# A change to a kernel

A Trainium2 kernel in raw Bass. Each change is traced through the code before it is run; then its result is given, and at the end why.

## The inputs

From the reference program:

~~~python
kernel_name = 'mk_gnn_resnorm_d4_gnn_r16_b71bc1'
~~~

The reference program's inputs, by name, type and shape:

~~~text
x: float32 [6250, 128]
src: int32 [106250]
dst: int32 [106250]
L0_gnn_lin_w: float32 [128, 128]
L0_gnn_lin_b: float32 [128]
L0_gnn_weight: float32 [3, 128, 128]
L0_gnn_w_ih: float32 [384, 128]
L0_gnn_w_hh: float32 [384, 128]
L0_gnn_b_ih: float32 [384]
L0_gnn_b_hh: float32 [384]
L1_gnn_hyperedge_weight: float32 [6250]
L1_gnn_W: float32 [128, 128]
L1_gnn_b: float32 [128]
L1_gnn_gamma: float32 [128]
L1_gnn_beta: float32 [128]
L2_gnn_kernel: float32 [128, 128]
L2_gnn_kernel1: float32 [128, 128]
L2_gnn_kernel2: float32 [128, 128]
L2_gnn_gamma: float32 [128]
L2_gnn_beta: float32 [128]
L3_gnn_We1: float32 [256, 128]
L3_gnn_be1: float32 [128]
L3_gnn_We2: float32 [128, 128]
L3_gnn_be2: float32 [128]
L3_gnn_Wn1: float32 [256, 128]
L3_gnn_bn1: float32 [128]
L3_gnn_Wn2: float32 [128, 128]
L3_gnn_bn2: float32 [128]
~~~

## The kernel

This version passes the check below. Parts that the changes do not touch are left out, as marked.

~~~python
import math
from contextlib import ExitStack
import concourse.bass as bass
from concourse import mybir
F32 = mybir.dt.float32
F32R = mybir.dt.float32r
F16 = mybir.dt.float16
BF16 = mybir.dt.bfloat16
I32 = mybir.dt.int32
I16 = mybir.dt.int16
U8 = mybir.dt.uint8
ALU = mybir.AluOpType
ACT = mybir.ActivationFunctionType
AX_X = mybir.AxisListType.X
P = 128
N = 6250
E = 106250
NB = (N + P - 1) // P
NBP = 52
NP = NBP * P
CB = 2
CN = CB * P
NODE_ITERS = NP // (2 * CN)
NC = 2 * NODE_ITERS
EC = 832
# ... lines 26 to 31 left out
W = 132
# ... lines 33 to 38 left out
ST = 250
# ... lines 40 to 44 left out
EXT = NB * P
EXT_BLOCKS = NBP - NB
assert (E - 1) // RUN <= NP - EXT
GROUPS = 13
GW = NP // GROUPS
KT = 4
TURNS = NBP // KT
TW = KT * GW
# ... lines 53 to 55 left out
RING = 4
SL = 8
SLW = EC // SL
SLE = P * SLW
SHIFTS = 12
TRIES = HALO // SHIFTS
BACK = [min(SLW, HALO - d * SLW) for d in range(-(-HALO // SLW))]
# ... lines 63 to 68 stand in the diff
for reach in (10, 11, 12):
    PIECES.append(-(-(E * GW * reach // N + (0 if reach == 12 else 256)) // P) - KEPT * SLW - sum(PIECES))
# ... lines 71 to 75 left out
FIRST_ORDER = list(range(GROUPS - 2)) + [GROUPS - 1]
FIRST_LAST = GROUPS - 2
EXT_FROM = len(FIRST_ORDER) * TURNS
LAST_FROM = EXT_FROM + len(FIRST_ORDER)
# ... lines 80 to 90 stand in the diff
        self.sem, self.base = sem, base
def wait(eng, sem, value):
    if isinstance(value, int) and value <= 0:
        return
    if isinstance(sem, Count):
        eng.wait_ge(sem.sem, value + sem.base)
    else:
        eng.wait_ge(sem, value)
def turns(eng, count, body, peeled=1):
    for i in range(peeled):
        body(i)
    with eng.Fori(peeled, count) as i:
        body(i)
def gnn(nc, d):
    ctx = ExitStack()
    with ctx:
        def sb(name, shape, dt=F32):
            return ctx.enter_context(nc.sbuf_tensor(name, shape, dt))
        def sem(name):
            return ctx.enter_context(nc.semaphore(name))
        def dram(name, shape, dt=F32):
            return nc.dram_tensor(name, shape, dt, kind="Internal").ap()
# ... lines 113 to 118 left out
        acc = sb("acc", [P, NBP * W])
        stage_r, stage = sb_as("stage", "stage_r", [P, NBP * W])
        tiles_r, big = sb_as("big", "tiles_r", [P, 2 * NP])
# ... lines 122 to 134 left out
        ident = sb("ident", [P, P])
        ident_h = sb("ident_h", [P, P], BF16)
        ident_c = sb("ident_c", [P, P], F16)
        degree = sb("degree", [P, TURNS + 1, NBP])
        ones = sb("ones", [P, P])
        iota = sb("iota", [P, P])
        lower = sb("lower", [P, P])
        sel_blocks = sb("sel_blocks", [P, P])
        step_down = sb("step_down", [P, P])
# ... lines 144 to 150 stand in the diff
        bmv = sb("bmv", [P, 2])
        st6 = sb("st6", [P, 2, CB, 6])
        row0 = sb("row0", [1, P])
        ext_f = sb("ext_f", [P, 40 + 3 * SL])
        ext_i = sb("ext_i", [P, 24 + 2 * SL], I32)
# ... lines 156 to 161 left out
        ps = ctx.enter_context(nc.psum_tensor("ps", [P, 8, 512], F32))
        acc_nm = acc[:, :].rearrange("p (b w) -> p b w", w=W)
        stage_nm = stage[:, :].rearrange("p (b w) -> p b w", w=W)
        stage_rows = stage[:, 0:NP].rearrange("p (b f) -> p b f", f=P)
# ... lines 166 to 172 stand in the diff
        w_e2 = w_late[:, 5 * P:6 * P]
        w_n1 = w_late[:, 6 * P:8 * P]
# ... lines 175 to 189 left out
        tail = NP + 14 * CN
# ... lines 191 to 208 left out
        first = edge_a[7][:, 0:EC]
# ... lines 210 to 235 left out
        zeros_h = rows_flat.bitcast(F16)[:, 0:TW]
        zeros_b = rows_flat.bitcast(BF16)[:, 0:GW]
        tile32 = [big[:, s * TW:(s + 1) * TW] for s in range(3)] + [rows_flat[:, 0:TW]]
        tile_r = [tiles_r[:, s * TW:(s + 1) * TW] for s in range(3)] + [rows_r[:, 0:TW]]
        raw_on = [onehot_flat.bitcast(F16)[:, s * TW:(s + 1) * TW] for s in range(2)]
# ... lines 241 to 254 stand in the diff
        adj_t = dram("adj_t", (CELLS + P * EC, 1), F16)
        adj_s = dram("adj_s", (CELLS, 1), F16)
        ext_node = dram("ext_node", (DX + SL * P, 1), I32)
        table = dram("table", (NP, P))
        degree_row = dram("degree_row", (NP, 1))
        stage_end = sem("stage_end")
# ... lines 261 to 265 left out
        tile_landed = [sem(f"tile_landed{s}") for s in range(RING)]
        rows_opened = sem("rows_opened")
        made = {}
        def S(name):
            if name not in made:
                made[name] = sem(name)
            return made[name]
# ... lines 273 to 297 stand in the diff
            return bass.ds(c * CB, CB)
        LIN_B, B_R, B_Z, B_IN, B_HN, HY_B, HY_G, HY_BE, AT_G, AT_BE, N1_B, SCALE, SHIFT = range(13)
# ... lines 300 to 307 left out
        def tile_blocks(eng, c, which="block"):
# ... lines 309 to 320 left out
        def groups_before(p):
            return GROUPS * p + (len(FIRST_ORDER) if p else 0)
# ... lines 323 to 328 left out
        def matrix(eng, p, body):
            before = turns_before(p)
            body(0, GROUPS - 1, before, 0)
            def groups_of(i):
                for n in range(LOOPED):
                    body(1 + n, LOOPED * i + n, before + TURNS * (1 + n), i)
            turns(eng, (GROUPS - 1) // LOOPED, groups_of)
        STEP = LOOPED * TURNS
        def lower_of(p):
            return lower_rows if p < GRU_LAYERS else lower_late_rows
        def raw_tile(p, s):
            return (raw_att if MODES[p] == "att" else raw_big)[s]
        def matrix_sp(p, sp):
            tiles = (adj_t if p < 4 else adj_s)[0:CELLS, :].rearrange("(r c) a -> r (c a)", c=ROW)
            def body(n, g, first_turn, i):
                for t in range(TURNS):
# ... lines 345 to 354 stand in the diff
        def landed(eng, first_turn, t, i, step=STEP):
            turn = first_turn + t
            eng.wait_ge(tile_landed[turn % RING], 16 * (turn // RING + 1) + 16 * (step // RING) * i)
        ALL, HEAD, REST = (0, KT), (0, 1), (1, KT)
        def first_sp(sp):
            tiles = adj_t[0:CELLS, :].rearrange("(r c) a -> r (c a)", c=ROW)
            def load(turn, g, t, blocks):
                wait(sp, S("cast_act"), turn - RING + 1)
                wait(sp, S("turned"), turn - RING + 1)
                span = slice(blocks[0] * GW, blocks[1] * GW)
                sp.dma_start(raw_tile(0, turn % RING)[:, span], tiles[g * P:(g + 1) * P, t * TW:(t + 1) * TW][:, span]
                             ).then_inc(tile_landed[turn % RING], 16)
            sp.wait_ge(S("need_ready"), 1)
            def group_there(g):
                sp.wait_ge(S("slab_done"), sp.value_load(need[0:1, g:g + 1], min_val=1, max_val=len(UNITS)))
            for n, g in enumerate(FIRST_ORDER):
                group_there(g)
                for t in range(TURNS):
                    load(TURNS * n + t, g, t, ALL if t < TURNS - 1 else HEAD)
            sp.wait_ge(S("at_ext"), 16 * EXT_BLOCKS)
            for n, g in enumerate(FIRST_ORDER):
                load(EXT_FROM + n, g, TURNS - 1, REST)
            group_there(FIRST_LAST)
            for t in range(TURNS):
                load(LAST_FROM + t, FIRST_LAST, t, ALL)
            for s in range(RING):
                sp.wait_ge(turned_stored[s], 16 * -(-(FIRST_TURNS - s) // RING))
        def first_act(act):
            def cast(turn, more, blocks):
                wait(act, S("tile_used"), turn - RING + 1 + more)
# ... lines 385 to 393 left out
            def body(n, g, before, first_turn, i):
# ... lines 395 to 443 left out
                    last.then_inc(S("tile_used"), 1)
# ... lines 445 to 457 left out
                last.then_inc(S("tile_used"), 1)
# ... lines 459 to 466 left out
        def first_dve(dve):
            def turned_out(turn, more, stored_more, g, t, blocks):
# ... lines 469 to 472 left out
                for j in range(KT):
                    last = nc.vector.tensor_scalar(turned[turn % RING][:, j, of, :].rearrange("p m c -> p (m c)"),
                                                   flips[turn % 2][:, j, of, :].rearrange("p m c -> p (m c)"),
                                                   1.0, None, ALU.mult, ALU.add,
                                                   accum_out=degree[:, t, bass.ds(g * KT + j, 1)])
                last.then_inc(S("cast_dve"), 1)
            def group_out(n, g, used):
                dve.wait_ge(S("tile_used"), used)
                nc.vector.tensor_copy(acc[:, bass.ds(g * GW, GW)], psum_fm(0, n)).then_inc(S("group_out"), 1)
            def body(n, g, before, first_turn, i):
# ... lines 483 to 487 left out
                dve.wait_ge(S("tile_used"), turn + 1 + LOOPED * i)
# ... lines 489 to 499 left out
            dve.wait_ge(S("tile_used"), EXT_FROM)
            nc.vector.tensor_copy(ext_cut, psum_fm(0, len(FIRST_ORDER) - 1)[:, P:P + DX]).then_inc(S("ext_cut"), 1)
# ... lines 502 to 505 left out
            g = FIRST_LAST
# ... lines 507 to 512 stand in the diff
                    turn, s = first_turn + t + STEP * i, (first_turn + t) % RING
                    wait(act, S("tile_used"), turn - RING + 1)
                    act.sem_inc(S("act_held"), 1)
                    for m in range(KT):
                        if n == 0 and KT * t + m == NB:
                            act.wait_ge(S("ext_kept"), p + 1)
                        nc.scalar.activation(tile32[s][:, m * GW:(m + 1) * GW], r_rows[:, bass.ds(g * GW, GW)],
                                             ACT.Relu, bias=col(MINUS_ONE),
                                             scale=stage_nm[:, KT * t + m, P + 1:P + 2]).then_inc(S("weight_act"), 1)
            def body(n, g, first_turn, i):
                for t in range(TURNS):
                    turn, s = first_turn + t + STEP * i, (first_turn + t) % RING
# ... lines 525 to 553 stand in the diff
                            pe.wait_ge(S("cast_dve"), turn + 1)
                        if n == 0 and k == NB:
                            last.then_inc(S("ext_done"), 1)
                            if mode == "fm":
# ... lines 558 to 562 left out
                            pe.wait_ge(S("ext_kept"), p + 1)
                        if mode == "fm":
                            tile = tile_r[s][:, m * GW:(m + 1) * GW]
                            cut = P if n == 0 and k >= NB else GW
                            nc.tensor.matmul(psum_fm(p, n)[:, 0:cut], upper_rows[:, k, :], tile[:, 0:cut],
                                             start=k == 0, stop=False, skip_group_check=True)
# ... lines 569 to 579 stand in the diff
        def split_ext(dve, p):
            dve.wait_ge(S("ext_flipped"), p + 1)
            upper(ext_cut, ps[:, 5, 0:DX]).then_inc(S("ext_upper"), 1)
            dve.wait_ge(S("ext_upper"), p + 1)
            rest(lower_of(p)[:, NB:NBP, :].rearrange("p b f -> p (b f)"), ps[:, 5, 0:DX], ext_cut)
# ... lines 585 to 604 stand in the diff
                if mode == "fm":
                    nc.vector.tensor_copy(ext_cut, psum_fm(p, 0)[:, P:P + DX]).then_inc(S("ext_cut"), 1)
# ... lines 607 to 627 stand in the diff
                            dve.wait_ge(S("weight_act"), KT * (turn - turns_before(p)) + m + 1)
                            last = nc.vector.scalar_tensor_tensor(part, part, 1.0, raw_tile(p, s)[:, m * GW:(m + 1) * GW],
                                                                  ALU.add, ALU.mult)
                            if n == 0 and KT * t + m == NB - 1:
# ... lines 632 to 641 stand in the diff
                        if n == 0 and t == TURNS - 1:
                            keep_ext()
# ... lines 644 to 648 left out
        def edge_pool(pool):
            idx_ready, summed = S("idx_ready"), S("summed")
            def body(i):
# ... lines 652 to 664 left out
        def edge_act(act):
# ... lines 666 to 668 left out
            def body(i):
# ... lines 670 to 740 left out
        def tslot(s):
            return ps[:, 4 + s, 0:CN]
        def flip_pe(tag, pe, src, c, s, ready):
            taken, done = F("flip_taken", tag), F("flip_done", tag)
            wait(pe, ready, c + 1)
            wait(pe, taken, c - 1)
            for b in range(CB):
                last = nc.tensor.transpose(ps[:, 4 + s, b * P:(b + 1) * P], src[:, b * P:(b + 1) * P], ident[:, :])
            last.then_inc(done.sem, 1)
# ... lines 750 to 763 left out
        def chain(dve):
            if not chained:
                chained.append(Steps(dve, "dve_chain", 0))
            return chained[0]
        def hold(eng):
            eng.sem_inc(S("held"), 1)
# ... lines 770 to 808 left out
        def norm_act(n, act):
# ... lines 810 to 812 left out
            def body(i):
                for s in range(CB):
                    b = i * 2 * CB + CB + s
                    blk = x_nm[:, bass.ds(b, 1), :].rearrange("p b f -> p (b f)")
                    nc.scalar.activation(blk, blk, ACT.Identity, bias=small[:, 3, bass.ds(b, 1)],
                                         scale=small[:, 1, bass.ds(b, 1)]).then_inc(S("act_normed"), 1)
            turns(act, NODE_ITERS, body)
        def safe_inverse_dve(dve, of):
            one = chain(dve)
            one(nc.vector.tensor_copy(small[:, 0, :], of))
            one(nc.vector.tensor_scalar(small[:, 2, :], small[:, 0, :], 0.0, None, ALU.is_gt))
            one(nc.vector.tensor_tensor(small[:, 1, :], small[:, 0, :], small[:, 2, :], ALU.mult))
            one(nc.vector.tensor_scalar(small[:, 3, :], small[:, 2, :], -1.0, 1.0, ALU.mult, ALU.add))
            one(nc.vector.tensor_tensor(small[:, 1, :], small[:, 1, :], small[:, 3, :], ALU.add))
            one(nc.vector.reciprocal(small[:, 1, :], small[:, 1, :]))
            one(nc.vector.tensor_tensor(small[:, 1, :], small[:, 1, :], small[:, 2, :], ALU.mult))
        def batch_dve(n_done, dve, src, gamma, beta, scale, shift):
            one = chain(dve)
# ... lines 831 to 840 left out
        def batch_act(n_done, act, scale):
            act.wait_ge(S("batch_var"), n_done + 1)
            nc.scalar.activation(scale, bmv[:, 1:2], ACT.Sqrt).then_inc(S("batch_std"), 1)
        def vec(ap):
            return ap.rearrange("(p a) -> p a", a=1)
        def tmp(j, s):
            return big[:, NP + (2 * j + s) * CN:NP + (2 * j + s + 1) * CN]
        def tmp_acc(j, s):
            return acc[:, (2 * j + s) * CN:(2 * j + s + 1) * CN]
        def zero_cells(act, out, g, name):
            nc.scalar.dma_start(out[g * P * ROW:(g + 1) * P * ROW, :].rearrange("(p k c) a -> p k (c a)", p=P, k=TURNS),
                                zeros_h.unsqueeze(1).to_broadcast([P, TURNS, TW])).then_inc(S(name), 16)
        block = ctx.enter_context(nc.Block())
# ... lines 854 to 883 stand in the diff
                full = (SL - 1) * SLE
                rows_full = (E - full) // SLW
# ... lines 886 to 891 left out
                sp.dma_start(slabs(view)[rows_full:rows_full + 1, SL - 1, 0:E - full - rows_full * SLW],
                             d[name][full + rows_full * SLW:E].rearrange("(p c) -> p c", p=1)).then_inc(S(landed_on), 16)
# ... lines 894 to 904 left out
            sp.wait_ge(S("padded"), 3)
            x_in(sp)
            for j, ap in ((LIN_B, d["L0_gnn_lin_b"]), (13, d["L0_gnn_b_ih"][0:P]), (14, d["L0_gnn_b_ih"][P:2 * P]),
                          (B_IN, d["L0_gnn_b_ih"][2 * P:3 * P]), (15, d["L0_gnn_b_hh"][0:P]),
                          (16, d["L0_gnn_b_hh"][P:2 * P]), (B_HN, d["L0_gnn_b_hh"][2 * P:3 * P]),
                          (HY_B, d["L1_gnn_b"]), (HY_G, d["L1_gnn_gamma"]), (HY_BE, d["L1_gnn_beta"]),
# ... lines 911 to 924 stand in the diff
            for k, e in enumerate((begins[1], begins[2], begins[3] - 1)):
# ... lines 926 to 938 left out
            sp.wait_ge(S("ext_stored"), 16 * SL)
            sp.dma_start(ext_i[:, 0:EXT_BLOCKS], ext_node[0:DX, :].rearrange("(k p) a -> p (k a)", p=P),
                         allow_slow_non_contiguous=True).then_inc(S("ext_moved"), 16)
# ... lines 942 to 951 stand in the diff
                            (w_att[:, 2 * P:3 * P], d["L2_gnn_kernel2"]),
# ... lines 953 to 962 left out
            sp.dma_start(degree_row.rearrange("(b p) a -> p (b a)", p=P), small[:, 4, :],
                         allow_slow_non_contiguous=True).then_inc(S("sp_moved"), 16)
# ... lines 965 to 990 left out
            full = NB - 1
# ... lines 992 to 1001 left out
        def _(pool):
# ... lines 1003 to 1085 left out
            for n in range(len(UNITS)):
# ... lines 1087 to 1090 left out
                if n < 2:
                    zeroed(GROUPS + n)
                if n == 2:
# ... lines 1094 to 1100 stand in the diff
                    pool.wait_ge(S("pairs_ready"), 1)
                    for g in range(TG):
                        nc.gpsimd.indirect_dma_start(pair_rows[:, g, :], None, edges.rearrange("(t e) a -> t (e a)", e=P),
# ... lines 1104 to 1108 left out
                    scatter_cells(adj_t, cell_at, f"at_written{n % 2}", unit_from(n) + c)
                if n == len(UNITS) - 2:
# ... lines 1111 to 1116 stand in the diff
            act.wait_ge(S("edges_in"), 64)
            zeroing = []
            act.wait_ge(S("consts"), 1)
            for groups_zeroed in ZEROED:
# ... lines 1121 to 1124 left out
                act.sem_inc(S("zeroed"), 1)
# ... lines 1126 to 1167 left out
                    nc.scalar.copy(x_fm[:, cslice(c)], tmp(6, s)).then_inc(Q("h_kept", p).sem, 1)
# ... lines 1169 to 1171 left out
                                   ).then_inc(Q("gru_copied", p).sem, 1)
# ... lines 1173 to 1195 left out
            for i in range(NODE_ITERS):
                wait(act, Q("gru_upper", 2), i + 1)
                nc.scalar.copy(upper_rows[:, i * 2 * CB:(i + 1) * 2 * CB, :].rearrange("p b f -> p (b f)"),
                               big[:, NP + i % 2 * 4 * P:NP + (i % 2 + 1) * 4 * P]).then_inc(Q("gru_copied", 2).sem, 1)
# ... lines 1200 to 1202 left out
            act.wait_ge(S("inverse_done"), 1)
            def hyper_scale(i):
# ... lines 1205 to 1220 stand in the diff
            def product_out(c, s):
# ... lines 1222 to 1237 stand in the diff
                for s in range(2):
                    c = 2 * i + s
                    wait(act, F("flip_done", "_hr"), c - 1)
                    nc.scalar.activation(tmp(0, s), big[:, cslice(c)], ACT.Relu,
                                         bias=col(SHIFT), scale=col(SCALE)).then_inc(S("hy_relu"), 1)
# ... lines 1243 to 1246 left out
            def copy_fm(tag):
                def body(i):
# ... lines 1249 to 1256 left out
            def exponentials(c, s):
# ... lines 1258 to 1263 left out
                for b in range(CB):
                    blk = bass.ds(c * CB + b, 1)
                    last = nc.scalar.activation(stage_nm[:, blk, 0:P].rearrange("p b f -> p (b f)"),
                                                ps[:, 4 + s, b * P:(b + 1) * P], ACT.Copy,
                                                scale=stage_nm[:, blk, P:P + 1].rearrange("p b f -> p (b f)"))
# ... lines 1269 to 1331 left out
        def _(pe):
# ... lines 1333 to 1514 left out
            for c in range(NC):
# ... lines 1516 to 1519 left out
                last.then_inc(S("flip_done"), 1)
# ... lines 1521 to 1523 left out
            def product(c, s):
                wait(pe, F("flip_taken", "_hy"), c + 1)
                wait(pe, S("hy_out"), c - 1)
                nc.tensor.matmul(ps[:, s, 0:CN], w_hyper[:, :], tmp(1, s), start=True, stop=True)\
                    .then_inc(S("hy_product"), 1)
# ... lines 1529 to 1535 stand in the diff
            product(NC - 1, 1)
# ... lines 1537 to 1629 left out
        def _(dve):
# ... lines 1631 to 1637 stand in the diff
            nc.vector.memset(cols[:, MINUS_ONE:MINUS_ONE + 1], -1.0)
# ... lines 1639 to 1641 left out
            def steps_up(step, asked):
                step(nc.vector.tensor_copy(last_dst, slabs(dst_s)[:, :, SLW - 1]))
                dve.sem_inc(asked, 1)
# ... lines 1645 to 1667 left out
            with dve.If(dve.value_load(flag[0:1, 0:1], min_val=0, max_val=E)):
# ... lines 1669 to 1671 left out
                for r in range(2):
# ... lines 1673 to 1677 left out
                    with dve.Fori(0, MASKB) as b:
                        counts = Steps(dve, "sort_counts", 1, MASKB * r)
                        counts.chunk(b)
                        counts(nc.vector.tensor_scalar(mask, bins, iota[:, bass.ds(b, 1)], None, ALU.is_equal, ALU.add,
                                                       accum_out=count_b[:, bass.ds(b, 1)]))
# ... lines 1683 to 1901 left out
            dve.wait_ge(S("pairs_ready"), 2)
# ... lines 1903 to 1909 stand in the diff
            step(nc.vector.tensor_scalar(ext_val[:, :], node_f, 0.0, None, ALU.is_gt))
# ... lines 1911 to 1916 left out
            dve.sem_inc(S("cells_ready"), 1)
# ... lines 1918 to 1934 left out
            for p in range(GRU_LAYERS):
# ... lines 1936 to 1944 left out
                    nc.vector.tensor_tensor(blk, blk, tslot(s), ALU.add).then_inc(S("flip_taken"), 1)
# ... lines 1946 to 1949 left out
                    upper(tmp(7, s), tslot(s)).then_inc(Q("gru_upper", p).sem, 1)
# ... lines 1951 to 1961 left out
                    nc.vector.tensor_tensor(tmp(6, s), tmp(5, s), tmp(3, s), ALU.add).then_inc(Q("h_ready", p).sem, 1)
# ... lines 1963 to 1977 left out
                if last_layer:
                    nc.vector.memset(x_nm[:, NB - 1:NBP, :], 0.0).then_inc(S("padded"), 1)
# ... lines 1980 to 1985 left out
                else:
                    keep_rows(NC - 2, 0)
# ... lines 1988 to 1994 stand in the diff
            one(nc.vector.tensor_copy(ext_f[:, 8:11], ext_i[:, 8:11]))
            one(nc.vector.tensor_copy(ext_f[:, 12:15], ext_i[:, 12:15]))
            for k in range(EXT_BLOCKS):
# ... lines 1998 to 2000 left out
            dve.sem_inc(S("sums_asked"), 1)
# ... lines 2002 to 2004 left out
            def split_late(i):
# ... lines 2006 to 2009 left out
                wait(dve, Q("gru_copied", 2), i - 1)
                hold(dve)
                x_of = x_nm[:, rows_of, :].rearrange("p b f -> p (b f)")
                upper(cut, x_of).then_inc(Q("gru_upper", 2).sem, 1)
                wait(dve, Q("gru_upper", 2), i + 1)
# ... lines 2015 to 2018 left out
            matrix_dve(3, dve)
# ... lines 2020 to 2042 stand in the diff
            def hyper_residual(i):
                for s in range(2):
                    c = 2 * i + s
                    blk = x_nm[:, bslice(c), :].rearrange("p b f -> p (b f)")
                    wait(dve, F("flip_done", "_hr"), c + 1)
                    nc.vector.tensor_tensor(blk, blk, tslot(s), ALU.add).then_inc(S("flip_taken"), 1)
# ... lines 2049 to 2084 left out
            one = chain(dve)
# ... lines 2086 to 2150 left out
~~~

## The check

Each version is built for the chip and then run in the instruction-level simulator with its race detector on. The run must end, and the outputs must be finite and agree with the reference within bounds. A version can fail by a data race, a semaphore race, a deadlock, NaN or inf, wrong values, a read of memory that it has not written, or a refusal by the build. The simulator fills memory that was never written with NaN and refuses most reads of bytes that still belong to an earlier tile.

## Change 1, to the kernel above

~~~diff
--- before.py
+++ after.py
@@ -63,6 +63,7 @@
 assert HALO % SHIFTS == 0 and TRIES % 4 == 0 and RUN > SLW and SL * SLE == P * EC
 ZEROED = [(GROUPS - 1, 0, 1), (2, 3, 4, 5), (6, 7, 8, 9, 10, 11)]
 PASS_TURNS = GROUPS * TURNS
+AW = P + 2
 RELAID = 2
 KEPT = SL - RELAID
 PIECES = []
@@ -80,11 +81,8 @@
 FIRST_TURNS = LAST_FROM + TURNS
 LOOPED = 4
 EDGE_PASS = 6
-VECTORS = 16
+VECTORS = 14
 LOW = 12
-PARTS = 3
-PW = P + 1
-PROW = PARTS * PW + 1
 DX = EXT_BLOCKS * P
 class Count:
     def __init__(self, sem, base):
@@ -144,7 +142,7 @@
         tile_iota = sb("tile_iota", [P, TP], F16)
         cols = sb("cols", [P, 24])
         small = sb("small", [P, 6, NBP])
-        hyper_w = sb("hyper_w", [P, NBP])
+        ext_w = sb("ext_w", [P, EXT_BLOCKS])
         mv = sb("mv", [P, NBP, 2])
         mv_chunk = sb("mv_chunk", [P, 2, CB, 2])
         bst = sb("bst", [P, NST, 6])
@@ -166,7 +164,6 @@
         upper_rows = stage_r[:, 0:NP].rearrange("p (b f) -> p b f", f=P)
         lower_rows = lower_r[:, :].rearrange("p (b f) -> p b f", f=P)
         lower_late_rows = lower_late[:, :].rearrange("p (b f) -> p b f", f=P)
-        parts = big[:, 0:NBP * PROW // 2].bitcast(BF16).rearrange("p (b w) -> p b w", w=PROW)
         w_comb = w_late[:, 0:9 * P].rearrange("p (l m) -> p l m", l=3)
         w_att = w_late[:, 0:3 * P]
         w_e1 = w_late[:, 3 * P:5 * P]
@@ -241,14 +238,17 @@
         raw_big = raw_on + [big[:, tail + s * TW // 2:tail + (s + 1) * TW // 2].bitcast(F16) for s in range(2)]
         raw_att = raw_on + [x_fm[:, s * TW // 2:(s + 1) * TW // 2].bitcast(F16) for s in range(2)]
         assert 3 * TW <= NP and 2 * CH * W >= TW and tail + TW <= 2 * NP
-        assert NBP * PROW // 2 <= tail
         ext_cut = big[:, NP:NP + DX]
         flips = [ps[:, 2 * q:2 * q + 2, :].rearrange("p b f -> p (b f)").bitcast(F16)
                  .rearrange("p (j m c) -> p j m c", j=KT, m=KT) for q in range(2)]
         turned = [big[:, at:at + TW // 2].bitcast(F16).rearrange("p (j m c) -> p j m c", j=KT, m=KT)
                   for at in [tail - (3 - s) * TW // 2 for s in range(3)] + [tail + TW]]
         assert tail - 3 * TW // 2 >= NP + DX and tail + 3 * TW // 2 <= 2 * NP and len(turned) == RING
+        weight_sums = degree[:, :, :].rearrange("p t k -> p (t k)")[:, 0:GROUPS * NBP]
+        weights_of = [big[:, tail - 3 * TW // 2 + k * GW:tail - 3 * TW // 2 + (k + 1) * GW] for k in range(2)]
+        weighed_out = big[:, tail - 3 * TW // 2 + 2 * GW:tail - 3 * TW // 2 + 3 * GW]
         edges = dram("edges", (P * EC, 1), I32)
+        hyper_row = dram("hyper_row", (NP, 1))
         relay_at = dram("relay_at", (RELAID * SLE, 1), I32)
         relay_val = dram("relay_val", (RELAID * SLE, 1), F16)
         edges_half = dram("edges_half", (P * EC, 1), I32)
@@ -273,25 +273,24 @@
         row_landed = [Count(S(f"at_written{h}"), 16 * sum(UNITS[h::2])) for h in range(2)] + \
             [Count(S(f"row_landed{s}"), 0) for s in range(2, 2 * CH)]
         turned_stored = [S(f"turned_stored{s}") for s in range(RING)]
+        weights_landed = [Count(S(f"turned_stored{s}"), 16 * -(-(FIRST_TURNS - s) // RING)) for s in range(2)]
+        def weights_before(p, s):
+            return (p - 1) * ((GROUPS + 1 - s) // 2)
         TURNED = ["_h0x", 0, 1, 2, "_hp", "_hy", "_hr", "_x2", "_x3"]
         CUT = ["_h0x", "_x2", "_x3"]
         def F(name, tag):
             return Count(S(name), NC * (CUT if name == "cut" else TURNED).index(tag))
         moves = {"rz_ready": NC, "nh_ready": NC, "r_ready": NC, "z_ready": NC, "n_ready": NC, "n_in": NC,
-                 "h_ready": NC, "h_kept": NC, "gru_upper": NC, "gru_copied": NC,
-                 "split_upper": NODE_ITERS, "split_rest": NODE_ITERS, "split_middle": NODE_ITERS}
+                 "h_ready": NC, "h_kept": NC, "gru_upper": NC, "gru_copied": NC}
         def Q(name, p):
             return Count(S(name), moves[name] * p)
-        MODES = ["fm", "fm", "fm", "fm", "parts", "att"]
-        WIDTHS = [P, P, P, P, PW, P + 2]
-        UNCAST = [0, 0, 0, 0, 0, PASS_TURNS]
+        MODES = ["fm", "fm", "fm", "fm", "fm", "att"]
+        WEIGHED = {1: ((0, 3), (0,)), 2: ((1,), (1, 3)), 3: ((2,), (2,))}
         def upper(out, value):
             return nc.vector.tensor_scalar(out.bitcast(I32), value.bitcast(I32), LOW, LOW, ALU.logical_shift_right,
                                            ALU.logical_shift_left)
         def rest(out, value, cut):
             return nc.vector.tensor_tensor(out, value, cut, ALU.subtract)
-        def part(r):
-            return parts[:, :, r * PW:(r + 1) * PW]
         def cslice(c):
             return bass.ds(c * CN, CN)
         def bslice(c):
@@ -345,10 +344,10 @@
                     turn, s = first_turn + t + STEP * i, (first_turn + t) % RING
                     if MODES[p] == "fm":
                         wait(sp, S("cast_act"), turn - RING + 1)
-                    if MODES[p] == "parts":
-                        wait(sp, S("tile_used"), turn - RING + 1)
-                    else:
-                        wait(sp, S("cast_dve"), turn - RING + 1 - UNCAST[p])
+                    wait(sp, S("cast_dve"), turn - RING + 1)
+                    if t == 0 and p in WEIGHED:
+                        sp.dma_start(weights_of[n % 2], hyper_row[bass.ds(g * GW, GW), :].rearrange("c a -> a c")
+                                     .to_broadcast([P, GW])).then_inc(weights_landed[n % 2].sem, 16)
                     sp.dma_start(raw_tile(p, s), tiles[bass.ds(g * P, P), t * TW:(t + 1) * TW]
                                  ).then_inc(tile_landed[s], 16)
             matrix(sp, p, body)
@@ -507,6 +506,7 @@
             for t in range(TURNS):
                 turned_out(LAST_FROM + t, 0, 0, g, t, ALL)
             group_out(2 * len(FIRST_ORDER), g, FIRST_TURNS)
+            chain(dve)(nc.vector.tensor_reduce(small[:, 4, :], degree[:, 0:TURNS, :].rearrange("p t k -> p k t"), AX_X, ALU.add))
         def matrix_act(p, act):
             def weighed(n, g, first_turn, i):
                 for t in range(TURNS):
@@ -525,29 +525,24 @@
                     landed(act, first_turn, t, i)
                     wait(act, S("tile_used"), turn - RING + 1)
                     nc.scalar.copy(tile_r[s][:, 0:TW // 2], raw_tile(p, s)[:, 0:TW // 2]).then_inc(S("cast_act"), 1)
-            if MODES[p] != "parts":
-                matrix(act, p, weighed if MODES[p] == "att" else body)
-        def psum_nm(p, n, m, w):
-            return ps[:, 4 * ((groups_before(p) + n) % 2) + m, 0:w]
+            matrix(act, p, weighed if MODES[p] == "att" else body)
+        def psum_nm(p, n, m):
+            return ps[:, 4 * ((groups_before(p) + n) % 2) + m, 0:AW]
         def psum_fm(p, n):
             return ps[:, 6 + (groups_before(p) + n) % 2, :]
         def matrix_pe(p, pe):
-            w, mode = WIDTHS[p], MODES[p]
+            mode = MODES[p]
             def body(n, g, first_turn, i):
                 wait(pe, S("group_out"), groups_before(p) + n - 1 + LOOPED * i)
                 for t in range(TURNS):
                     turn, s = first_turn + t + STEP * i, (first_turn + t) % RING
-                    if mode == "parts":
-                        landed(pe, first_turn, t, i)
                     for m in range(KT):
                         k = KT * t + m
                         if mode == "att":
                             if n == 0 and k == NB - 1:
                                 pe.wait_ge(S("weighed_first"), 1)
                             elif m == 0 or n == 0 and k == NB:
-                                pe.wait_ge(S("cast_dve"), turn + 1 - UNCAST[p])
-                        elif mode == "parts":
-                            pass
+                                pe.wait_ge(S("cast_dve"), turn + 1)
                         elif m == 0:
                             pe.wait_ge(S("cast_act"), turn + 1)
                         elif m == KT // 2:
@@ -569,11 +564,9 @@
                             last = nc.tensor.matmul(psum_fm(p, n)[:, 0:cut], lower_of(p)[:, k, :], tile[:, 0:cut],
                                                     start=False, stop=k == NBP - 1, skip_group_check=True)
                             continue
-                        tile, moving, width = (raw_tile(p, s), parts, PARTS * PW) if mode == "parts" else \
-                            (tile32[s], stage_nm, w)
-                        tile = tile[:, m * GW:(m + 1) * GW]
+                        tile = tile32[s][:, m * GW:(m + 1) * GW]
                         for j in range(1 if n == 0 and k >= NB else KT):
-                            last = nc.tensor.matmul(psum_nm(p, n, j, width), tile[:, j * P:(j + 1) * P], moving[:, k, 0:width],
+                            last = nc.tensor.matmul(psum_nm(p, n, j), tile[:, j * P:(j + 1) * P], stage_nm[:, k, 0:AW],
                                                     start=k == 0, stop=k == NBP - 1, skip_group_check=True)
                     last.then_inc(S("tile_used"), 1)
             matrix(pe, p, body)
@@ -585,20 +578,14 @@
             nc.vector.tensor_copy(upper_rows[:, NB:NBP, :].rearrange("p b f -> p (b f)"), ext_cut
                                   ).then_inc(S("ext_kept"), 1)
         def matrix_dve(p, dve):
-            w, mode = WIDTHS[p], MODES[p]
-            def summed_parts(q, count):
-                return ps[:, q:q + count, 0:PARTS * PW].rearrange("p b (r w) -> p b w r", r=PARTS)
+            mode = MODES[p]
             def group_out(n, g, used):
                 dve.wait_ge(S("tile_used"), used)
                 if mode == "fm":
                     nc.vector.tensor_copy(acc[:, bass.ds(g * GW, GW)], psum_fm(p, n)).then_inc(S("group_out"), 1)
                     return
                 q = 4 * ((groups_before(p) + n) % 2)
-                if mode == "parts":
-                    nc.vector.tensor_reduce(acc_nm[:, bass.ds(g * KT, KT), 0:w], summed_parts(q, KT), AX_X, ALU.add
-                                            ).then_inc(S("group_out"), 1)
-                    return
-                nc.vector.tensor_copy(acc_nm[:, bass.ds(g * KT, KT), 0:w], ps[:, q:q + KT, 0:w]
+                nc.vector.tensor_copy(acc_nm[:, bass.ds(g * KT, KT), 0:AW], ps[:, q:q + KT, 0:AW]
                                       ).then_inc(S("group_out"), 1)
             def keep_ext():
                 dve.wait_ge(S("ext_done"), p)
@@ -607,21 +594,20 @@
                     split_ext(dve, p)
                     return
                 q = 4 * (groups_before(p) % 2)
-                if mode == "parts":
-                    one = chain(dve)
-                    value = stage_nm[:, NB:NBP, 0:PW]
-                    one(nc.vector.tensor_reduce(value, summed_parts(q + 1, EXT_BLOCKS), AX_X, ALU.add))
-                    one(nc.vector.tensor_copy(part(0)[:, NB:NBP, :], value))
-                    one(rest(value, value, part(0)[:, NB:NBP, :]))
-                    one(nc.vector.tensor_copy(part(1)[:, NB:NBP, :], value))
-                    rest(part(2)[:, NB:NBP, :], value, part(1)[:, NB:NBP, :]).then_inc(S("ext_kept"), 1)
-                    return
-                nc.vector.tensor_copy(stage_nm[:, NB:NBP, 0:w], ps[:, q + 1:q + KT, 0:w]).then_inc(S("ext_kept"), 1)
+                nc.vector.tensor_copy(stage_nm[:, NB:NBP, 0:AW], ps[:, q + 1:q + KT, 0:AW]).then_inc(S("ext_kept"), 1)
+            def weighed(n, g, first_turn, t, i):
+                if t == 0:
+                    wait(dve, weights_landed[n % 2], 16 * weights_before(p, n % 2) + 16 * (n // 2 + 1) + 16 * (LOOPED // 2) * i)
+                    hold(dve)
+                for m in WEIGHED[p][t % 2]:
+                    if KT * t + m < NB:
+                        nc.vector.scalar_tensor_tensor(weighed_out, raw_tile(p, (first_turn + t) % RING)[:, m * GW:(m + 1) * GW],
+                                                       1.0, weights_of[n % 2], ALU.mult, ALU.mult,
+                                                       accum_out=weight_sums[:, bass.ds(g * NBP + KT * t + m, 1)])
             def body(n, g, first_turn, i):
                 for t in range(TURNS):
                     turn, s = first_turn + t + STEP * i, (first_turn + t) % RING
-                    if mode != "parts":
-                        landed(dve, first_turn, t, i)
+                    landed(dve, first_turn, t, i)
                     if mode == "att":
                         for m in range(KT):
                             part = tile32[s][:, m * GW:(m + 1) * GW]
@@ -632,10 +618,9 @@
                                 last.then_inc(S("weighed_first"), 1)
                                 keep_ext()
                         last.then_inc(S("cast_dve"), 1)
-                    elif mode == "parts":
-                        if n == 0 and t == TURNS - 1:
-                            keep_ext()
                     else:
+                        if p in WEIGHED:
+                            weighed(n, g, first_turn, t, i)
                         wait(dve, S("tile_used"), turn - RING + 1)
                         nc.vector.tensor_copy(tile_r[s][:, TW // 2:TW], raw_tile(p, s)[:, TW // 2:TW]
                                               ).then_inc(S("cast_dve"), 1)
@@ -854,30 +839,6 @@
         def x_in(sp):
             sp.dma_start(x_nm[:, 0:NB - 1, :], d["x"][0:(NB - 1) * P, :].rearrange("(b p) f -> p b f", p=P)).then_inc(S("x_in"), 16)
             sp.dma_start(x_nm[0:N - (NB - 1) * P, NB - 1, :], d["x"][(NB - 1) * P:N, :]).then_inc(S("x_in"), 16)
-        def four(t, i, w):
-            return t[:, bass.ds(i * 2 * CB, 2 * CB), 0:w]
-        def split_act(p, act, source, w, ready):
-            def first(i):
-                ready(i)
-                act.sem_inc(S("act_held"), 1)
-                nc.scalar.copy(four(part(0), i, w), four(source, i, w)).then_inc(S("split_upper"), 1)
-            def second(i):
-                wait(act, Q("split_rest", p - 4), i + 1)
-                act.sem_inc(S("act_held"), 1)
-                nc.scalar.copy(four(part(1), i, w), four(stage_nm, i, w)).then_inc(S("split_middle"), 1)
-            turns(act, NODE_ITERS, first)
-            turns(act, NODE_ITERS, second)
-        def split_dve(p, dve, source, w):
-            def first(i):
-                wait(dve, Q("split_upper", p - 4), i + 1)
-                hold(dve)
-                rest(four(stage_nm, i, w), four(source, i, w), four(part(0), i, w)).then_inc(S("split_rest"), 1)
-            def second(i):
-                wait(dve, Q("split_middle", p - 4), i + 1)
-                hold(dve)
-                rest(four(part(2), i, w), four(stage_nm, i, w), four(part(1), i, w))
-            turns(dve, NODE_ITERS, first)
-            turns(dve, NODE_ITERS, second)
         @block.sync
         def _(sp):
             def edges_load(view, name, landed_on):
@@ -911,14 +872,12 @@
                           (AT_G, d["L2_gnn_gamma"]), (AT_BE, d["L2_gnn_beta"]), (N1_B, d["L3_gnn_bn1"])):
                 sp.dma_start(col(j), vec(ap)).then_inc(S("vectors_in"), 16)
             sp.dma_start(col(E2_B), vec(d["L3_gnn_be2"])).then_inc(S("vectors_in"), 16)
-            full = NB - 1
-            sp.wait_ge(S("padded"), 4)
-            sp.dma_start(hyper_w[:, 0:full], d["L1_gnn_hyperedge_weight"][0:full * P].rearrange("(b p) -> p b", p=P),
-                         allow_slow_non_contiguous=True).then_inc(S("vectors_in"), 16)
-            sp.dma_start(hyper_w[0:N - full * P, full:NB], vec(d["L1_gnn_hyperedge_weight"][full * P:N]))\
-                .then_inc(S("vectors_in"), 16)
+            sp.dma_start(hyper_row[0:N, :].rearrange("(p c) a -> p (c a)", p=ST // 5), d["L1_gnn_hyperedge_weight"]
+                         .rearrange("(p c) -> p c", p=ST // 5)).then_inc(S("ext_moved"), 16)
             sp.wait_ge(S("consts"), 2)
             sp.dma_start(ext_node.rearrange("(p c) a -> p (c a)", p=P), zeros_h[:, 0:2 * (DX // P + SL)].bitcast(I32))\
+                .then_inc(S("ext_moved"), 16)
+            sp.dma_start(hyper_row[N:EXT, :].rearrange("(p c) a -> p (c a)", p=1), zeros_h[0:1, 0:2 * (EXT - N)].bitcast(F32))\
                 .then_inc(S("ext_moved"), 16)
             sp.wait_ge(S("cells_ready"), 1)
             begins = [KEPT * SLE + P * sum(PIECES[0:k]) for k in range(len(PIECES))]
@@ -942,10 +901,17 @@
             sp.wait_ge(S("vectors_in"), 16 * VECTORS)
             end_stage(sp, nc.sync)
             for p in range(GRU_LAYERS):
-                matrix_sp(p, sp) if p else first_sp(sp)
+                if p == 0:
+                    first_sp(sp)
+                    sp.wait_ge(S("ext_stored"), 16 * (SL + EXT_BLOCKS))
+                    sp.dma_start(hyper_row[EXT:NP, :].rearrange("(k p) a -> p (k a)", p=P), ext_w[:, :],
+                                 allow_slow_non_contiguous=True).then_inc(S("ext_moved"), 16)
+                    sp.wait_ge(S("ext_moved"), 16 * 5)
+                else:
+                    matrix_sp(p, sp)
                 end_stage(sp, nc.sync)
                 if p == GRU_LAYERS - 1:
-                    sp.wait_ge(S("padded"), 5)
+                    sp.wait_ge(S("padded"), 4)
                     x_in(sp)
                 end_stage(sp, nc.sync)
             for ap, src in ((w_att[:, 0:P], d["L2_gnn_kernel"]), (w_att[:, P:2 * P], d["L2_gnn_kernel1"]),
@@ -1094,7 +1060,7 @@
                     pool.wait_ge(S("zeroed"), len(ZEROED))
                 if n == SL // 2:
                     pool.wait_ge(S("cells_ready"), SL + 1)
-                    pool.wait_ge(S("ext_moved"), 16)
+                    pool.wait_ge(S("ext_moved"), 48)
                     for t in range(SL):
                         nc.gpsimd.indirect_dma_start(ext_node, bass.IndirectOffsetOnAxis(ext_i[:, 24 + t:25 + t], 0),
                                                      ext_i[:, 24 + SL + t:25 + SL + t], None).then_inc(S("ext_stored"), 16)
@@ -1111,6 +1077,9 @@
                     pool.wait_ge(S("cells_ready"), SL + 2)
                     scatter_ext(adj_t, 16, "at_ext")
             unit_written(len(UNITS) - 1)
+            for k in range(EXT_BLOCKS):
+                nc.gpsimd.indirect_dma_start(ext_w[:, k:k + 1], None, hyper_row[0:N, :],
+                                             bass.IndirectOffsetOnAxis(ext_i[:, k:k + 1], 0)).then_inc(S("ext_stored"), 16)
             edge_pool(pool)
         @block.scalar
         def _(act):
@@ -1205,16 +1174,19 @@
                 for s in range(2):
                     c = 2 * i + s
                     wait(act, F("flip_done", "_hp"), c + 1)
-                    for n in range(CB):
-                        b = c * CB + n
-                        last = nc.scalar.activation(stage_nm[:, bass.ds(b, 1), 0:P].rearrange("p b f -> p (b f)"),
-                                                    ps[:, 4 + s, n * P:(n + 1) * P],
-                                                    ACT.Copy, scale=small[:, 1, bass.ds(b, 1)])
+                    wait(act, S("split_rest"), c - 1)
+                    for b in range(CB):
+                        last = nc.scalar.activation(tmp(0, s)[:, b * P:(b + 1) * P], ps[:, 4 + s, b * P:(b + 1) * P],
+                                                    ACT.Copy, scale=small[:, 1, bass.ds(c * CB + b, 1)])
                     last.then_inc(S("flip_taken"), 1)
+                    if not (isinstance(c, int) and c == 0):
+                        hyper_upper(c - 1, 1 - s)
+            def hyper_upper(c, s):
+                act.wait_ge(S("split_rest"), c + 1)
+                nc.scalar.copy(upper_rows[:, bslice(c), :].rearrange("p b f -> p (b f)"), tmp(1, s)
+                               ).then_inc(S("split_upper"), 1)
             turns(act, NODE_ITERS, hyper_scale)
-            def scaled_ready(i):
-                wait(act, F("flip_taken", "_hp"), (i + 1) * 2)
-            split_act(4, act, stage_nm, PW, scaled_ready)
+            hyper_upper(NC - 1, 1)
             end_stage(act, nc.scalar)
             matrix_act(4, act)
             end_stage(act, nc.scalar)
@@ -1222,16 +1194,13 @@
                 act.wait_ge(S("hy_product"), c + 1)
                 nc.scalar.activation(big[:, cslice(c)], ps[:, s, 0:CN], ACT.Identity, bias=col(HY_B))\
                     .then_inc(S("hy_out"), 1)
+            for c in range(2):
+                product_out(c, c)
             def hyper_product(i):
                 for s in range(2):
-                    c = 2 * i + s
-                    wait(act, F("flip_done", "_hy"), c + 1)
-                    wait(act, S("hy_product"), c - 1)
-                    nc.scalar.copy(tmp(1, s), tslot(s)).then_inc(S("flip_taken"), 1)
-                    if not (isinstance(c, int) and c == 0):
-                        product_out(c - 1, 1 - s)
-            turns(act, NODE_ITERS, hyper_product)
-            product_out(NC - 1, 1)
+                    product_out(2 * i + s, s)
+            with act.Fori(1, NODE_ITERS) as i:
+                hyper_product(i)
             batch_act(0, act, col(SCALE))
             end_stage(act, nc.scalar)
             def hyper_relu(i):
@@ -1529,7 +1498,10 @@
             def hyper_product(i):
                 for s in range(2):
                     c = 2 * i + s
-                    flip_pe("_hy", pe, tmp(0, s), c, s, S("hy_scaled"))
+                    wait(pe, S("hy_scaled"), c + 1)
+                    wait(pe, F("flip_taken", "_hy"), c - 1)
+                    nc.tensor.matmul(ps[:, 4 + s, 0:CN], ones[:, :], tmp(0, s), start=True, stop=True
+                                     ).then_inc(S("flip_done"), 1)
                     if not (isinstance(c, int) and c == 0):
                         product(c - 1, 1 - s)
             turns(pe, NODE_ITERS, hyper_product)
@@ -1631,7 +1603,6 @@
             for view in (dst_s, src_s):
                 nc.vector.memset(view[:, slab(SL - 1)], PAD_NODE).then_inc(S("padded"), 1)
             nc.vector.memset(x_nm[:, NB - 1:NBP, :], 0.0).then_inc(S("padded"), 1)
-            nc.vector.memset(hyper_w[:, :], 0.0).then_inc(S("padded"), 1)
             step = chain(dve)
             nc.vector.memset(ones_row, 1.0)
             nc.vector.memset(small[:, :, :], 0.0)
@@ -1903,7 +1874,7 @@
             dve.wait_ge(S("vectors_in"), 16 * VECTORS)
             nc.vector.tensor_tensor(col(B_R), col(13), col(15), ALU.add)
             step(nc.vector.tensor_tensor(col(B_Z), col(14), col(16), ALU.add))
-            dve.wait_ge(S("ext_moved"), 32)
+            dve.wait_ge(S("ext_moved"), 64)
             node_f, node, node_a, node_b = ext_f[:, 16:19], ext_i[:, 0:3], ext_f[:, 20:23], ext_f[:, 24:27]
             node_ai, node_bi = ext_f[:, 28:31].bitcast(I32), ext_f[:, 32:35].bitcast(I32)
             step(nc.vector.tensor_copy(node_f, node))
@@ -1988,7 +1959,6 @@
                     keep_rows(NC - 1, 1)
                 end_stage(dve, nc.vector)
             one = chain(dve)
-            one(nc.vector.tensor_reduce(small[:, 4, :], degree[:, 0:TURNS, :].rearrange("p t k -> p k t"), AX_X, ALU.add))
             node = ext_i[:, 0:EXT_BLOCKS]
             one(nc.vector.tensor_scalar(ext_i[:, 8:11], node, P - 1, None, ALU.bitwise_and))
             one(nc.vector.tensor_scalar(ext_i[:, 12:15], node, 7, None, ALU.logical_shift_right))
@@ -2020,23 +1990,42 @@
             end_stage(dve, nc.vector)
             dve.sem_inc(S("degree_ready"), 1)
             safe_inverse_dve(dve, small[:, 4, :])
-            chain(dve)(nc.vector.tensor_copy(stage_nm[:, :, P], hyper_w[:, :]))
             dve.sem_inc(S("inverse_done"), 1)
-            split_dve(4, dve, stage_nm, PW)
+            def hyper_split(i):
+                for s in range(2):
+                    c = 2 * i + s
+                    wait(dve, F("flip_taken", "_hp"), c + 1)
+                    wait(dve, S("split_upper"), c - 1)
+                    hold(dve)
+                    upper(tmp(1, s), tmp(0, s)).then_inc(S("split_cut"), 1)
+                    wait(dve, S("split_cut"), c + 1)
+                    rest(lower_late_rows[:, bslice(c), :].rearrange("p b f -> p (b f)"), tmp(0, s), tmp(1, s)
+                         ).then_inc(S("split_rest"), 1)
+            turns(dve, NODE_ITERS, hyper_split)
             end_stage(dve, nc.vector)
             matrix_dve(4, dve)
             end_stage(dve, nc.vector)
-            safe_inverse_dve(dve, acc_nm[:, :, P])
+            one = chain(dve)
+            one(nc.vector.memset(small[:, 5, :], 0.0))
+            one(nc.vector.tensor_reduce(small[:, 5, 0:NB], weight_sums.rearrange("p (g b) -> p b g", b=NBP)[:, 0:NB, :],
+                                        AX_X, ALU.add))
+            safe_inverse_dve(dve, small[:, 5, :])
+            def node_scaled(c, s):
+                wait(dve, F("flip_done", "_hy"), c + 1)
+                wait(dve, S("hy_product"), c - 1)
+                nc.vector.tensor_tensor(tmp(1, s), acc[:, cslice(c)], ps[:, 4 + s, 0:CN], ALU.mult).then_inc(S("flip_taken"), 1)
             def node_scale(i):
                 for s in range(2):
                     c = 2 * i + s
                     wait(dve, F("flip_done", "_hy"), c - 1)
                     for b in range(CB):
-                        last = nc.vector.tensor_scalar(tmp(0, s)[:, b * P:(b + 1) * P],
-                                                       acc_nm[:, bass.ds(c * CB + b, 1), 0:P].rearrange("p b f -> p (b f)"),
+                        last = nc.vector.tensor_scalar(tmp(0, s)[:, b * P:(b + 1) * P], ident[:, :],
                                                        small[:, 1, bass.ds(c * CB + b, 1)], None, ALU.mult)
                     last.then_inc(S("hy_scaled"), 1)
+                    if not (isinstance(c, int) and c == 0):
+                        node_scaled(c - 1, 1 - s)
             turns(dve, NODE_ITERS, node_scale)
+            node_scaled(NC - 1, 1)
             dve.wait_ge(S("hy_out"), 2 * NODE_ITERS)
             batch_dve(0, dve, big, col(HY_G), col(HY_BE), col(SCALE), col(SHIFT))
             end_stage(dve, nc.vector)
~~~

### Trace

1. Hunks in order.
 - Constants: `AW`; `VECTORS` 16 to 14; `PARTS`, `PW`, `PROW` go.
 - SBUF: `hyper_w` [P,52] becomes `ext_w` [P,3]; the `parts` view goes; `weight_sums` views `degree`; `weights_of` and `weighed_out` view `big`; DRAM gains `hyper_row`.
 - Semaphores: `weights_landed` reuses `turned_stored0/1`. `MODES[4]` becomes "fm"; `WEIGHED` is new.
 - Matrix pass: SP loads weights, the degree reduce moves into `first_dve`, and the ACT/PE/DVE "parts" branches go.
 - SP prologue: `hyper_row` stores, `padded` and `ext_moved` counts. Pool: gathers of `ext_w`.
 - ACT, PE and DVE: new `hyper_scale`/`hyper_split` and `node_scale`/`node_scaled`.

2. Counts of `vectors_in` and `padded`. Two weight DMAs leave, so 16 to 14 agrees. The `hyper_w` memset drops one `padded`; three increments precede `padded, 3`, and the last layer's memset gives 4, which is what SP now awaits. Both close.

3. Count of `ext_moved`. SP issues `hyper_row[0:N]`, the `ext_node` zeros and `hyper_row[N:EXT]`: 48, awaited by Pool before its scatter. The `ext_i` load makes 64, awaited by DVE. The `hyper_row[EXT:NP]` store makes 80 = `16 * 5`. Each value needs every DMA issued so far, so partial increments cannot meet it. Shapes: N = 6250 = 50*125; EXT - N = 6272 - 6250 = 22 floats from 44 halves.

4. Can the `ext_w` gather read early? It reads `ext_i[:, 0:3]` and `hyper_row[0:N]`. Pool has waited `ext_moved` 48 for the rows, and `cells_ready` `SL + 2` before `scatter_ext`; DVE gives its late `cells_ready` after waiting 64. SP waits `ext_stored` 16*(SL+3) before reading `ext_w`. The earlier wait for `16 * SL` cannot be met by gathers, since they follow `cells_ready`, which follows that wait. `ext_w[p,k]` goes to row EXT + 128k + p, the right place.

5. Weights ring. GW = 512, TURNS = 13, slot n%2. Group sequence 0, then 1..4, 5..8, 9..12: slot 0 has 7 loads, slot 1 has 6, and `(GROUPS + 1 - s) // 2` gives 7 and 6. First trip n=0: 16*1. n=4, i=0: 16*3. Middle trip i=1, n=1 (sequence 5, third odd): 16*(1+2) = 48. Last i=2, n=4 (sequence 12): 16*(3+4) = 112. FIRST_TURNS = 12*13 + 12 + 13 = 181, so the bases are 46 and 45 times 16, all of which `first_sp` has awaited. Reuse: the load at t=0 follows `cast_dve` at turn-3, past all 13 turns of group n-2; DVE issues its weighing before that `cast_dve`. Across passes `end_stage` lies between.

6. Bytes in `big`. tail = 6656 + 3584 = 10240; weights occupy columns 7168 to 8192 and `weighed_out` 8192 to 8704. `tile_r` ends at 6144, `ext_cut` at 7040, raw tiles start at 10240. `split_late` uses columns up to 7680 before pass 3; is SP held until that ends? The lines around are left out; matrix passes and conversions are printed separated by `end_stage` for passes 1, 2 and 4.

7. Algebra of the weight sums. A tile of `adj_t` holds source rows k and destination group columns; multiplied by the destination weight and summed along the free dimension it gives the weighted degree of k. Even t: {0,3}, {1}, {2}; odd t: {0}, {1,3}, {2}. Every m appears once. t=12 holds blocks 48..51 and only 48 passes `< NB`. Extension columns carry their node's weight; padding 6250..6271 has zero. All 13*49 used cells of the 676 are written. `small[:, 5, NB:]` is memset to zero.

8. Does `weight_sums` destroy the degree? `degree[:, 0:13, :]` is the same 676 columns, but the reduce into `small[:, 4, :]` now stands at the end of `first_dve`, before pass 1.
 Is that reduce ordered after the `accum_out` writes of the last turns? `turned_out` increments `cast_dve`; `group_out` waits only `tile_used` 181. Whether PE has waited for the last `cast_dve` is in lines left out. The Trainium skill's VectorE page says a same-engine read-after-write can be stale, yet one intervening DVE op removes it; the `group_out` copy is such an op. On silicon this closes; the detector's view remains an uncertainty.

9. `weighed_out` is rewritten by successive DVE instructions and never read. VectorE is strict FIFO by the TensorE page, and the content is unused. The accumulators go to distinct columns.

10. Pass 4 in "fm" mode. `cast_act`, `cast_dve`, `ext_cut`, `ext_flipped`, `ext_upper` and `ext_kept` now advance in pass 4 as in 0..3. For pass 5, PE waits `cast_dve` turn+1 with `UNCAST` gone, consistent with casts in every pass. `lower_of(4)` is `lower_late_rows`, filled by `hyper_split`.

11. `hyper_scale` by hand. c=0: ACT fills `tmp(0,0)`, flip_taken 1; DVE cuts, awaits `split_cut` 1, writes rest, `split_rest` 1. c=1: ACT fills `tmp(0,1)`, then copies `tmp(1,0)`, `split_upper` 1. c=2: ACT needs `split_rest` 1; DVE needs `split_upper` 1. Last: `hyper_upper(NC - 1, 1)` needs `split_rest` 52. No cycle, both buffers guarded.

12. `node_scale` by hand. c=0: DVE scales the identity, `hy_scaled` 1; PE multiplies by `ones` into bank 4. c=1: DVE gives `hy_scaled` 2, then `node_scaled(0)` reads bank 4, flip_taken 1; PE fills bank 5 and runs `product(0)` after that. c=2: PE needs flip_taken 1; DVE needs flip_done 1. `product` into bank s waits `hy_out` c-1; ACT emits c=0,1, then 2..51. The last product needs flip_taken 52 from `node_scaled(NC - 1, 1)`. `tmp(1,s)` is reused after `hy_product` c-1. ones.T @ diag(scale) puts each node's scale on every row, matching feature-major `acc`. One PSUM input only: legal on DVE.

13. Weighing. Counts, buffers and algebra agree. The riskiest access is the moved reduce of `degree`, closed on silicon by the intervening copy but dependent on hidden waits for the detector; next is the weights load beside `split_late`. Neither is shown to fail, so the forecast is a pass with moderate confidence.

Verdict before the run: it passes the check (chance of passing: 66 in 100).

### Result

The version failed with a data race.

~~~text
RaceCondition: Single-core race (core 0)
READ(degree) without proper synchronization with prior op WRITE(degree) which is DVE instruction #1379, but this READ is only synchronized with DVE instructions through #1378.
Prior Instruction I-32148 : DVE TensorScalarPtr out=[dt.float16@big_set+24576:[[26624, 128], [1, 512]], dt.float32@degree_set+616:[[728, 128], [1, 1]]] in=[dt.float16@ps_set+2048:[[8192, 128], [1, 512]], 1] op0=AluOpType.mult reverse0=False op1=AluOpType.add reverse1=False apply_transpose=False is_tensor_scalar_addr=False is_scalar_tensor_tensor=False is_tensor_tensor_scan=False negate_second_output=False 
Current Instruction I-32161 : DVE TensorReduce out=[dt.float32@small_set+208:[[312, 128], [1, 52]]] in=[dt.float32@degree_set:[[728, 128], [1, 52], [52, 13]]] op=AluOpType.add axis=AxisListType.X  update:S[dve_chain]++1
~~~

## Trying a fix

Step 8 named this read. Offset 616 = 11·52+44: #1379 is `turned_out` at `t` 11, `g` 11, `j` 0, turn 179; #1378 likely ends turn 178. The moved `tensor_reduce` needs all 181 `cast_dve` increments; `tile_used` does not cover them, so DVE must wait for `FIRST_TURNS`.

~~~diff
--- before.py
+++ after.py
@@ -507,4 +507,5 @@
                 turned_out(LAST_FROM + t, 0, 0, g, t, ALL)
             group_out(2 * len(FIRST_ORDER), g, FIRST_TURNS)
+            dve.wait_ge(S("cast_dve"), FIRST_TURNS)
             chain(dve)(nc.vector.tensor_reduce(small[:, 4, :], degree[:, 0:TURNS, :].rearrange("p t k -> p k t"), AX_X, ALU.add))
         def matrix_act(p, act):
~~~

Each `turned_out` gives one `cast_dve` after its last `accum_out`, so 181 covers turns 179 and 180 as well. The next increment comes from DVE itself in pass 1, behind the wait. The count rests partly on left-out calls, but PE's `turn + 1` waits agree with it. The larger risk is a hidden second fault: repeated unsynchronised writes of `weighed_out`, or the weights load beside `split_late`. Chance of passing: 66 in 100.

The patched version failed with a data race.

~~~text
RaceCondition: Single-core race (core 0)
WRITE(big) without proper synchronization with prior op WRITE(big) which is DVE instruction #1571, but this WRITE is only synchronized with DVE instructions through #1570.
Prior Instruction I-32336 : DVE TensorScalarPtr out=[dt.float32@big_set+8192:[[13312, 128], [1, 512]], dt.float32@degree_set+624:[[728, 128], [1, 1]]] in=[dt.float16@onehot_set+2048:[[4096, 128], [1, 512]], 1, dt.float32@big_set+7168:[[13312, 128], [1, 512]]] op0=AluOpType.mult reverse0=False op1=AluOpType.mult reverse1=False apply_transpose=False is_tensor_scalar_addr=False is_scalar_tensor_tensor=True is_tensor_tensor_scan=False negate_second_output=False 
[cut]
~~~

### A second try, on top of the first

The first fault is gone, and another one that it hid now shows; the message is cut before its current instruction. Big offset 8192 is `weighed_out`. Degree offset 624 = 12·52 is group 12, block 0: #1571 is pass 1's first weighing. Pass 1 lists (0, 3) for even `t`, so the write of `m` 3 likely follows with no wait on #1571; later weighings reuse the same columns. Queue order is not completion to the detector, although the product is never read. Distinct outputs for 637 weighings do not fit, so each must count and the next must wait. Passes 1, 2 and 3 hold 19, 18 and 12 per group. `split_cut`, otherwise used only later and by DVE, can carry the counts if `hyper_split` starts at `GROUPS * NB`.

~~~diff
--- before.py
+++ after.py
@@ -601,9 +601,17 @@
                     wait(dve, weights_landed[n % 2], 16 * weights_before(p, n % 2) + 16 * (n // 2 + 1) + 16 * (LOOPED // 2) * i)
                     hold(dve)
+                def in_group(q, count):
+                    return sum(1 for u in range(count) for v in WEIGHED[q][u % 2] if KT * u + v < NB)
+                per = in_group(p, TURNS)
+                done = GROUPS * sum(in_group(q, TURNS) for q in WEIGHED if q < p) + per * n + in_group(p, t)
                 for m in WEIGHED[p][t % 2]:
                     if KT * t + m < NB:
+                        wait(dve, S("split_cut"), done + per * LOOPED * i)
+                        hold(dve)
                         nc.vector.scalar_tensor_tensor(weighed_out, raw_tile(p, (first_turn + t) % RING)[:, m * GW:(m + 1) * GW],
                                                        1.0, weights_of[n % 2], ALU.mult, ALU.mult,
-                                                       accum_out=weight_sums[:, bass.ds(g * NBP + KT * t + m, 1)])
+                                                       accum_out=weight_sums[:, bass.ds(g * NBP + KT * t + m, 1)]
+                                                       ).then_inc(S("split_cut"), 1)
+                        done += 1
             def body(n, g, first_turn, i):
                 for t in range(TURNS):
@@ -2000,5 +2008,5 @@
                     hold(dve)
                     upper(tmp(1, s), tmp(0, s)).then_inc(S("split_cut"), 1)
-                    wait(dve, S("split_cut"), c + 1)
+                    wait(dve, S("split_cut"), GROUPS * NB + c + 1)
                     rest(lower_late_rows[:, bslice(c), :].rearrange("p b f -> p (b f)"), tmp(0, s), tmp(1, s)
                          ).then_inc(S("split_rest"), 1)
~~~

Every weighing now waits for the completion of the previous one, across turns, groups and passes. The counts close: 13·(19+18+12) = 637 = `GROUPS * NB`, and `hyper_split` waits from there, so DVE waits only for increments already issued and cannot deadlock on them. No semaphore is added. What remains is a third hidden fault, such as the weights load beside `split_late`, or a left-out use of `split_cut`. Chance of passing: 70 in 100.

The patched version passed the check.

The run confirms both waits: the patched version passed, though not on a chip. The patch cures both faults. That 637 distinct outputs do not fit does not give "so each must count", which is false: six outputs in rotation would do, if the left-out lines leave room for them, since `landed` implies SP's wait on `cast_dve` four turns back and four turns hold at most six weighings. "Otherwise used only later and by DVE" holds for printed lines; left-out ones were guessed at.

## Why change 1 failed

The rule comes from the messages: a DVE read, or a DVE write to the same bytes, needs a wait that covers the earlier DVE write, directly or through other engines' waits, or an explicit drain between the two, and queue order alone does not count, even where nobody reads the bytes. Before the change the reduce stood in a later stage, after `end_stage(dve, nc.vector)`, and `weighed_out` did not exist.

On a chip (not run) harm is unlikely. The Trainium skill's VectorE page measures stale same-engine reads, but says that one intervening DVE op removes them. The copy in `group_out` lies between the last accumulation and the reduce.

The trace in hindsight. Step 8 found the exact place and asked the right question, then let "one intervening DVE op removes it" close it. That speaks for silicon, while the check runs a race detector. The printed code shows `tile_used` as the last wait and no DVE wait for the final value of `cast_dve`, whereas `split_ext` and the new `hyper_split` do wait for DVE's own results. Step 13 then weighed this as a pass. Steps 11 and 12 also miscount, without bearing on the failure: `NODE_ITERS` is 6656 / 512 = 13, so `NC` is 26. The last waits are for 26, not 52, and the last chunk is 25, not 51.

Step 9 closed `weighed_out` with "VectorE is strict FIFO", though queue order does not show that the earlier write has landed. The run of the first try showed this as a second race of the failing version, and the patched version removes it.

To carry over. When a DVE read of DVE results moves from behind a stage end to just after their producer, find an explicit drain between them, or a wait whose value requires an increment by the last producing instruction or by a later compute instruction or drain of the same queue (a later `sem_inc` or nop does not count); the wait may also reach DVE through other engines' waits. Ask the same of a scratch output that successive DVE instructions rewrite, even if it is never read. Judge the race detector separately from the skill page's silicon measurement.
